# A change to a kernel

A Trainium2 kernel in Tile for eight cores. Each change is traced through the code before it is run; then its result is given, and at the end why.

## The inputs

From the reference program:

~~~python
kernel_name = 'mk_recurrent_d2_jaxref_r8_f25901'
~~~

The reference program's inputs, by name, type and shape, before any split over the cores:

~~~text
L0_attn_hidden_states: bfloat16 [4, 1024, 128]
L0_attn_w_q: bfloat16 [1024, 128]
L0_attn_w_k: bfloat16 [256, 128]
L0_attn_w_v: bfloat16 [256, 128]
L0_attn_w_o: bfloat16 [128, 1024]
L0_attn_w_kgen: bfloat16 [3, 128]
L0_attn_b_kgen: bfloat16 [3]
L0_attn_w_conv: bfloat16 [128, 1, 3]
L0_attn_b_conv: bfloat16 [128]
L0_ffn_Wr: bfloat16 [128, 8]
L0_ffn_br: bfloat16 [8]
L0_ffn_W1: bfloat16 [8, 128, 512]
L0_ffn_b1: bfloat16 [8, 512]
L0_ffn_W2: bfloat16 [8, 512, 128]
L0_ffn_b2: bfloat16 [8, 128]
L1_attn_Wqkv: bfloat16 [1536, 128]
L1_attn_Wo: bfloat16 [128, 512]
L1_ffn_router_w: bfloat16 [128, 16]
L1_ffn_router_b: bfloat16 [16]
L1_ffn_w1: bfloat16 [16, 128, 256]
L1_ffn_b1: bfloat16 [16, 256]
L1_ffn_w2: bfloat16 [16, 256, 128]
L1_ffn_b2: bfloat16 [16, 128]
~~~

## The kernel

This version passes the check below.

~~~python
import numpy as np
import ml_dtypes
import concourse.bass as bass
import concourse.tile as tile
from concourse import mybir
F32 = mybir.dt.float32
BF = mybir.dt.bfloat16
F16 = mybir.dt.float16
U32 = mybir.dt.uint32
AF = mybir.ActivationFunctionType
ALU = mybir.AluOpType
AX = mybir.AxisListType
ET = mybir.EngineType
RG = [list(range(8))]
NEG = -1e30
def input_shard_spec():
    return {"L0_attn_hidden_states": (("core_a", "core_b"), None, None)}
def _tables():
    eye = np.eye(128, dtype=np.float32)
    ind = (np.arange(128)[:, None] // 8 == np.arange(16)[None, :]).astype(np.float32)
    pos = np.arange(1024, dtype=np.float32)[:, None]
    div = np.exp(np.arange(0, 64, 2, dtype=np.float32) * np.float32(-np.log(10000.0) / 64))
    ang = pos * div
    pe = np.stack([np.sin(ang), np.cos(ang)], -1).reshape(1024, 64).astype(np.float32)
    peT = pe.reshape(4, 128, 2, 64).transpose(3, 0, 2, 1).reshape(64, 1024)
    pek = np.concatenate([peT, peT], 0)
    peq = np.stack([pek.reshape(128, 4, 2, 128)[:, :, hb].reshape(128, 512) / 8 for hb in range(2)])
    q = np.arange(128)
    masks = []
    for hb in range(2):
        tk = (2 * q[None, :] + np.arange(2)[:, None]).reshape(256)
        m = np.where(tk[None, :] <= 2 * q[:, None] + hb, 0.0, NEG).astype(np.float32)
        wide = np.concatenate([np.zeros((128, 768), np.float32), m], 1)
        mT = m.reshape(128, 2, 128).transpose(2, 1, 0).reshape(128, 256)
        masks.append(np.concatenate([wide, mT], 1))
    return dict(
        bfc=np.concatenate([eye, ind], 1).astype(ml_dtypes.bfloat16),
        idh=eye.astype(np.float16),
        c64=np.full((1, 8192), 64.0, np.float16),
        pek=pek.astype(np.float16),
        peq=peq.astype(np.float16),
        msk=np.stack(masks).astype(ml_dtypes.bfloat16),
    )
def kernel(tc, ins, outs):
    nc = tc.nc
    T = {k: nc.inline_tensor(v, name="tab_" + k) for k, v in _tables().items()}
    pid = nc.partition_id()
    hb = pid % 2
    r0 = (pid // 2) * 2
    with tc.sbuf_pool(name="sb", bufs=1) as sb, tc.sbuf_pool(name="wk", bufs=2) as wk, \
            tc.psum_pool(name="psS", bufs=2) as psS, tc.psum_pool(name="ps1", bufs=1) as ps1, \
            tc.tile_pool(name="dram", bufs=1, space=bass.MemoryType.DRAM) as dr:
        with nc.allow_low_precision(reason="16-bit operands for matmul"):
            _body(tc, nc, ins, outs[0], T, hb, r0, sb, wk, psS, ps1, dr)
def _body(tc, nc, ins, out, T, hb, r0, sb, wk, psS, ps1, dr):
    V, A, G, P, SP = nc.vector, nc.scalar, nc.gpsimd, nc.tensor, nc.sync
    A.preload_act_table_set("natural_log_exp_and_others")
    def S_tile(name="S", shape=(128, 1024), dt=F32):
        return psS.tile(list(shape), dt, name=name, tag="S")
    def mm(shape, dt=F32, name="mm"):
        return ps1.tile(shape, dt, name=name, tag="mm", bufs=2)
    def load(name, shape, src, eng=SP, dt=BF):
        t = sb.tile(shape, dt, name=name)
        eng.dma_start(out=t[:], in_=src)
        return t
    xs = sb.tile([128, 4, 2, 128], BF, name="xs")
    xv = ins["L0_attn_hidden_states"][0].rearrange("(Q p a) e -> p Q a e", Q=4, a=2)
    SP.dma_start(out=xs[:, 0:2], in_=xv[:, 0:2])
    A.dma_start(out=xs[:, 2:4], in_=xv[:, 2:4])
    idh = load("idh", [128, 128], T["idh"][:, :], A, F16)
    bfc = load("bfc", [128, 144], T["bfc"][:, :])
    idb = bfc[:, 0:128]
    ind = bfc[:, 128:144]
    stg = wk.tile([128, 4096], BF, name="stg", tag="E", bufs=4)
    wq_n = stg[:, 0:1024].rearrange("p (c e) -> p c e", c=8)
    A.dma_start(out=wq_n, in_=ins["L0_attn_w_q"][:, :].rearrange("(p c) e -> p c e", c=8))
    wkv_n = stg[:, 1024:1536].rearrange("p (s c e) -> p s c e", s=2, c=2)
    SP.dma_start(out=wkv_n[:, 0], in_=ins["L0_attn_w_k"][:, :].rearrange("(p c) e -> p c e", c=2))
    SP.dma_start(out=wkv_n[:, 1], in_=ins["L0_attn_w_v"][:, :].rearrange("(p c) e -> p c e", c=2))
    wconv = load("wconv", [128, 3], ins["L0_attn_w_conv"][:, :, :].rearrange("e o k -> e (o k)"), A)
    bconv = load("bconv", [128, 1], ins["L0_attn_b_conv"][:].rearrange("(e o) -> e o", o=1), A)
    wkgen = load("wkgen", [128, 3], ins["L0_attn_w_kgen"][:, :].rearrange("k e -> e k"))
    bkgen = load("bkgen", [128, 3], ins["L0_attn_b_kgen"][:].partition_broadcast(128))
    Wr = load("Wr", [128, 8], ins["L0_ffn_Wr"][:, :])
    br = load("br", [128, 8], ins["L0_ffn_br"][:].partition_broadcast(128))
    ones = sb.tile([128, 512], F16, name="ones")
    V.memset(ones[:], 1.0)
    epsb = sb.tile([128, 1], F32, name="epsb")
    V.memset(epsb[:], 1e-5)
    mhalf = sb.tile([128, 1], F32, name="mhalf")
    V.memset(mhalf[:], -0.5)
    zer = sb.tile([1, 512], F16, name="zer")
    G.memset(zer[:], 0.0)
    xnT = sb.tile([128, 1026], F16, name="xnT")
    G.memset(xnT[:, 0:1], 0.0)
    G.memset(xnT[:, 1025:1026], 0.0)
    for i in range(6):
        wu = S_tile("wu", [128, 512])
        P.matmul(wu[:], lhsT=ones[:, 0:128], rhs=ones[:], start=True, stop=True)
    def rstd_of(var, n, name):
        t = wk.tile([128, n], F32, name=name + "_l")
        A.activation(t[:], var, AF.Ln, bias=epsb[:])
        r = wk.tile([128, n], F32, name=name + "_r")
        A.activation(r[:], t[:], AF.Exp, scale=-0.5)
        return r
    xn = stg[:, 2048:3072].bitcast(F16).rearrange("p (i e) -> p i e", i=8)
    mv = wk.tile([128, 8, 2], F32, name="mv")
    rss = []
    for h in range(2):
        for i in range(4 * h, 4 * h + 4):
            st = wk.tile([128, 6], F32, name="st", bufs=4)
            V.bn_stats(out=st[:], in_=xs[:, i // 2, i % 2])
            V.bn_aggr(out=mv[:, i], in_=st[:])
        rss.append(rstd_of(mv[:, 4 * h:4 * h + 4, 1], 4, "ln0"))
    wqT = sb.tile([128, 1024], BF, name="wqT")
    wkD = sb.tile([128, 4, 2, 64], BF, name="wkD")
    wvT = sb.tile([128, 256], BF, name="wvT")
    tk = mm([128, 4, 128], BF, name="tk")
    for s in range(2):
        for c in range(2):
            P.transpose(tk[:, 2 * s + c], wkv_n[:, s, c], idb)
    for u in range(2):
        A.copy(out=wkD[:, :, u, :].rearrange("e g (m c) -> e c g m", c=2),
               in_=tk[:, 0:2].rearrange("e c (g m) -> e c g m", g=4))
    for h in range(2):
        for i in range(4 * h, 4 * h + 4):
            V.tensor_scalar(out=xn[:, i], in0=xs[:, i // 2, i % 2], scalar1=mv[:, i, 0:1],
                            scalar2=rss[h][:, i - 4 * h:i - 4 * h + 1], op0=ALU.subtract, op1=ALU.mult)
        tp = S_tile("tpx", [128, 4, 128], F16)
        for a in range(4):
            P.transpose(tp[:, a], xn[:, 4 * h + a], idh[:])
        (V.tensor_copy if h else A.copy)(
            out=xnT[:, 1 + 512 * h:513 + 512 * h].rearrange("e (Q p a) -> e Q a p", Q=2, a=2),
            in_=tp[:].rearrange("e (Q a) p -> e Q a p", Q=2))
    for c0 in range(0, 8, 4):
        tq = mm([128, 4, 128], BF, name="tq")
        for c in range(4):
            P.transpose(tq[:, c], wq_n[:, c0 + c], idb)
        A.copy(out=wqT[:].rearrange("e (p c) -> e c p", c=8)[:, c0:c0 + 4], in_=tq[:])
    A.copy(out=wvT[:].rearrange("e (p c) -> e c p", c=2), in_=tk[:, 2:4])
    wcf = sb.tile([128, 4], F32, name="wcf")
    G.tensor_copy(out=wcf[:, 0:3], in_=wconv[:])
    G.tensor_copy(out=wcf[:, 3:4], in_=bconv[:])
    dg = sb.tile([128, 3, 128], BF, name="dg")
    for j in range(3):
        G.tensor_scalar(out=dg[:, j], in0=idb, scalar1=wcf[:, j:j + 1], scalar2=None, op0=ALU.mult)
    wkr = sb.tile([128, 11], F32, name="wkr")
    G.tensor_copy(out=wkr[:, 0:3], in_=wkgen[:])
    G.tensor_copy(out=wkr[:, 3:11], in_=Wr[:])
    xown = xnT[:, 1:1025].rearrange("e (n b) -> e b n", b=2)[:, bass.ds(hb, 1), :]
    hT = sb.tile([128, 1024], F16, name="hT")
    for h in range(2):
        cp = S_tile("cp", [128, 512])
        for j in range(3):
            P.matmul(cp[:], lhsT=dg[:, j], rhs=xnT[:, 512 * h + j:512 * h + j + 512], start=(j == 0), stop=(j == 2))
        if h == 0:
            A.activation(hT[:, 0:512], cp[:], AF.Identity, bias=wcf[:, 3:4])
        else:
            V.tensor_scalar(out=hT[:, 512:1024], in0=cp[:], scalar1=wcf[:, 3:4], scalar2=None, op0=ALU.add)
    hown = hT[:].rearrange("e (n b) -> e b n", b=2)[:, bass.ds(hb, 1), :]
    cps = mm([128, 1])
    for i in range(8):
        P.matmul(cps[:], lhsT=xn[:, i], rhs=ones[:, 0:1], start=(i == 0), stop=(i == 7))
    ctxb = sb.tile([128, 128], F32, name="ctxb")
    V.tensor_scalar(out=ctxb[:], in0=cps[:].to_broadcast([128, 128]), scalar1=1.0 / 1024, scalar2=None, op0=ALU.mult)
    gps = mm([128, 11])
    P.matmul(gps[:], lhsT=ctxb[:], rhs=wkr[:], start=True, stop=True)
    dyn = sb.tile([128, 3], F32, name="dyn")
    V.tensor_tensor(out=dyn[:], in0=gps[:, 0:3], in1=bkgen[:], op=ALU.add)
    sc = sb.tile([128, 8], F32, name="sc")
    V.tensor_tensor(out=sc[:], in0=gps[:, 3:11], in1=br[:], op=ALU.add)
    A.activation(dyn[:], dyn[:], AF.Exp, scale=-1.0)
    V.tensor_scalar(out=dyn[:], in0=dyn[:], scalar1=1.0, scalar2=None, op0=ALU.add)
    V.reciprocal(out=dyn[:], in_=dyn[:])
    gt = sb.tile([128, 1], F32, name="gt")
    V.tensor_reduce(out=gt[:], in_=dyn[:], axis=AX.X, op=ALU.add)
    gsq = sb.tile([128, 1], F32, name="gsq")
    V.tensor_scalar(out=gsq[:], in0=gt[:], scalar1=gt[:], scalar2=1.0 / 72, op0=ALU.mult, op1=ALU.mult)
    gv = sb.tile([128, 1], F32, name="gv")
    V.tensor_scalar(out=gv[:], in0=gt[:], scalar1=1.0 / (3 * (16.0 + 1e-9)), scalar2=None, op0=ALU.mult)
    qT = sb.tile([128, 8, 512], F16, name="qT")
    kT = sb.tile([128, 4, 1024], F16, name="kT")
    va = sb.tile([128, 8, 256], F16, name="va")
    def qk_first():
        kp = S_tile("kp")
        for h in range(2):
            P.matmul(kp[:, 512 * h:512 * h + 512], lhsT=wkD[:, 0].rearrange("e u d -> e (u d)"),
                     rhs=hT[:, 512 * h:512 * h + 512], start=True, stop=True)
        A.copy(out=kT[:, 0], in_=kp[:])
        qp = S_tile("qp")
        for u in range(2):
            P.matmul(qp[:, 512 * u:512 * u + 512], lhsT=wqT[:, 128 * u:128 * u + 128], rhs=hown, start=True, stop=True)
        V.tensor_scalar(out=qT[:, 0:2], in0=qp[:].rearrange("p (u n) -> p u n", u=2), scalar1=gsq[:], scalar2=None, op0=ALU.mult)
    def k_piece(g, h):
        kp = mm([128, 512], name="kq")
        P.matmul(kp[:], lhsT=wkD[:, g].rearrange("e u d -> e (u d)"),
                 rhs=hT[:, 512 * h:512 * h + 512], start=True, stop=True)
        (A.copy if g == 1 else V.tensor_copy)(out=kT[:, g, 512 * h:512 * h + 512], in_=kp[:])
    def q_piece(g, u):
        qp = mm([128, 512], name="kq")
        P.matmul(qp[:], lhsT=wqT[:, 256 * g + 128 * u:256 * g + 128 * u + 128], rhs=hown, start=True, stop=True)
        V.tensor_scalar(out=qT[:, 2 * g + u], in0=qp[:], scalar1=gsq[:], scalar2=None, op0=ALU.mult)
    def v_piece(g):
        vp = mm([128, 2, 256])
        for u in range(2):
            P.matmul(vp[:, u], lhsT=hT[:, 2 * g + u::8], rhs=wvT[:], start=True, stop=True)
        V.tensor_scalar(out=va[:, 2 * g:2 * g + 2], in0=vp[:], scalar1=gv[:], scalar2=None, op0=ALU.mult)
    m8 = sb.tile([128, 8], F32, name="m8")
    V.max(out=m8[:], in_=sc[:])
    i8 = sb.tile([128, 8], U32, name="i8")
    V.max_index(out=i8[:], in_max=m8[:], in_values=sc[:])
    ex = SP.value_load(i8[0:1, 0:1], min_val=0, max_val=7)
    W1s = load("W1s", [128, 512], ins["L0_ffn_W1"][bass.ds(ex, 1)].rearrange("o h f -> (o h) f"))
    W2s = load("W2s", [128, 4, 128], ins["L0_ffn_W2"][bass.ds(ex, 1)].rearrange("o (p c) h -> (o p) c h", c=4))
    b1r = load("b1r", [1, 512], ins["L0_ffn_b1"][bass.ds(ex, 1)])
    b2r = load("b2r", [1, 128], ins["L0_ffn_b2"][bass.ds(ex, 1)])
    stg2 = wk.tile([128, 4096], BF, name="stg2", tag="E", bufs=4)
    wo_n = stg2[:, 0:1024]
    SP.dma_start(out=wo_n, in_=ins["L0_attn_w_o"][:, :])
    wo1_n = stg2[:, 1024:1536]
    SP.dma_start(out=wo1_n, in_=ins["L1_attn_Wo"][:, :])
    wl1 = stg2[:, 1536:3072].rearrange("p (c e) -> p c e", c=12)
    for hh in range(2):
        for q in range(3):
            SP.dma_start(
                out=wl1[64 * hh:64 * hh + 64, 4 * q:4 * q + 4],
                in_=ins["L1_attn_Wqkv"][:, :].rearrange("(x h s d) e -> h s d x e", h=2, s=3, d=64)[hh, q])
    pek = load("pek", [128, 1024], T["pek"][:, :], dt=F16)
    peq = load("peq", [128, 512], T["peq"][bass.ds(hb, 1)].rearrange("o d n -> (o d) n"), dt=F16)
    msk = load("msk", [128, 1280], T["msk"][bass.ds(hb, 1)].rearrange("o d n -> (o d) n"))
    rw = load("rw", [128, 16], ins["L1_ffn_router_w"][:, :])
    rb = load("rb", [1, 16], ins["L1_ffn_router_b"][:].rearrange("(o e) -> o e", o=1))
    b1n = load("b1n", [16, 256], ins["L1_ffn_b1"][:, :])
    b2n = load("b2n", [16, 128], ins["L1_ffn_b2"][:, :])
    w1 = load("w1", [128, 16, 256], ins["L1_ffn_w1"][:, :, :].rearrange("g h i -> h g i"))
    w2 = load("w2", [128, 16, 2, 128], ins["L1_ffn_w2"][:, :, :].rearrange("g (p c) h -> p g c h", c=2))
    sg = sb.tile([128, 512], F32, name="sg")
    g0s = sb.tile([128, 512], F32, name="g0s")
    hm0 = sb.tile([128, 4, 512], F16, name="hm0")
    b1s = sb.tile([128, 4], F32, name="b1s")
    xo = sb.tile([128, 4, 128], BF, name="xo")
    def silu_steps(g, s):
        def a():
            A.activation(s, g, AF.Exp, scale=-1.0)
            V.tensor_scalar(out=s, in0=s, scalar1=1e18, scalar2=None, op0=ALU.min)
        def b():
            A.activation(s, s, AF.Ln, bias=1.0)
        def c():
            A.activation(s, s, AF.Exp, scale=-1.0)
            V.tensor_tensor(out=s, in0=g, in1=s, op=ALU.mult)
        return a, b, c
    def ffn0_pieces():
        st = {}
        def bias():
            b1p = mm([128, 4])
            for c in range(4):
                P.matmul(b1p[:, c:c + 1], lhsT=b1r[:, c::4], rhs=ones[0:1, 0:1], start=True, stop=True)
            V.tensor_copy(out=b1s[:], in_=b1p[:])
        def up(c):
            fp = mm([128, 512])
            P.matmul(fp[:], lhsT=W1s[:, c::4], rhs=xown, start=True, stop=True)
            V.tensor_scalar(out=hm0[:, c], in0=fp[:], scalar1=b1s[:, c:c + 1], scalar2=0.0, op0=ALU.add, op1=ALU.max)
        def down(Q):
            if Q % 2 == 0:
                st["g"] = mm([128, 2, 128])
            gq = st["g"][:, Q % 2]
            for c in range(4):
                P.matmul(gq, lhsT=hm0[:, c, 128 * Q:128 * Q + 128], rhs=W2s[:, c], start=(c == 0), stop=False)
            P.matmul(gq, lhsT=ones[0:1, 0:128], rhs=b2r[:], start=False, stop=True)
            if Q % 2 == 1:
                V.tensor_copy(out=g0s[:, 128 * (Q - 1):128 * (Q + 1)], in_=st["g"][:].rearrange("p j e -> p (j e)"))
        return [bias] + [lambda c=c: up(c) for c in range(4)] + [lambda Q=Q: down(Q) for Q in range(4)]
    G.tensor_copy(out=xo[:], in_=xs[:].rearrange("p Q a e -> p a Q e")[:, bass.ds(hb, 1)].rearrange("p o Q e -> p (o Q) e"))
    woT = sb.tile([128, 8, 128], BF, name="woT")
    wl1T = sb.tile([128, 3, 4, 128], BF, name="wl1T")
    wo1T = sb.tile([128, 4, 128], BF, name="wo1T")
    b1T = sb.tile([128, 2, 16], F32, name="b1T")
    def late_pieces():
        def wo(c0):
            t = mm([128, 4, 128], BF, name="tw")
            for c in range(4):
                P.transpose(t[:, c], wo_n[:, 128 * (c0 + c):128 * (c0 + c) + 128], idb)
            V.tensor_copy(out=woT[:, c0:c0 + 4], in_=t[:])
        def wl(q):
            t = mm([128, 4, 128], BF, name="tw")
            for c in range(4):
                P.transpose(t[:, c], wl1[:, 4 * q + c], idb)
            if q == 0:
                V.tensor_scalar(out=wl1T[:, q], in0=t[:], scalar1=0.125, scalar2=None, op0=ALU.mult)
            else:
                V.tensor_copy(out=wl1T[:, q], in_=t[:])
        def w1o():
            t = mm([128, 4, 128], BF, name="tw")
            for c in range(4):
                P.transpose(t[:, c], wo1_n[:, 128 * c:128 * c + 128], idb)
            V.tensor_copy(out=wo1T[:], in_=t[:])
        def b1():
            t = mm([128, 2, 16], BF, name="tb")
            for c in range(2):
                P.transpose(t[:, c], b1n[:, c::2], idb[0:16, 0:16])
            V.tensor_copy(out=b1T[:], in_=t[:])
        return [lambda: wo(0), lambda: wo(4), lambda: wl(0), lambda: wl(1), lambda: wl(2), w1o, b1]
    x1 = sb.tile([128, 4, 128], F32, name="x1")
    xnj = sb.tile([128, 4, 128], F16, name="xnj")
    xp = sb.tile([128, 4, 2, 128], F16, name="xp")
    kP = sb.tile([128, 4, 1024], F16, name="kP")
    ka = sb.tile([65, 8, 1024], F16, name="ka")
    SP.dma_start(out=ka[64:65].rearrange("p h n -> p (h n)"), in_=T["c64"][:, :])
    qP = sb.tile([128, 4, 4, 128], F16, name="qP")
    qa = sb.tile([65, 4, 8, 128], F16, name="qa")
    v1 = sb.tile([128, 8, 8, 65], F16, name="v1")
    G.memset(v1[:, :, :, 64:65], 1.0)
    ceh = sb.tile([128, 4, 16], F16, name="ceh")
    ceT = sb.tile([16, 4, 128], F16, name="ceT")
    g1 = sb.tile([128, 512], F32, name="g1")
    sl = sb.tile([128, 512], F32, name="sl")
    def exchange(src, dst):
        with tc.collective(replica_groups=RG, shared_outs=[dst], sems=1) as cc:
            (recv,) = cc.sems
            inc = cc.remote_dma_broadcast_einops(dst, src, remote_sem=recv, repeat="R p f -> S p R f")
            cc.wait_inc(recv, inc, acquire=[dst])
    oTs = {}
    Es, Ws, avs, rbcs, mvs = {}, {}, {}, {}, {}
    def l0_score(n, ip):
        Q, g = n // 4, n % 4
        if ip == 0:
            Es[n] = wk.tile([128, 2, 8, 256], BF, name="E", tag="E", bufs=4)
        E = Es[n]
        S = S_tile()
        Sv = S[:].rearrange("p (h i q) -> p h i q", h=2, i=2)
        for i in range(2):
            for hh in range(2):
                P.matmul(Sv[:, hh, i], lhsT=kT[64 * hh:64 * hh + 64, g, 2 * ip + i::8],
                         rhs=qT[64 * hh:64 * hh + 64, 2 * g:2 * g + 2, 128 * Q:128 * Q + 128], start=True, stop=True)
        A.activation(E[:, :, 2 * ip:2 * ip + 2, :], Sv, AF.Exp)
    def l0_den(n):
        E = Es[n]
        dn = ps1.tile([128, 4, 16], F32, name="dn", tag="dt")
        for hh in range(2):
            for u in range(2):
                for i in range(8):
                    P.matmul(dn[:, 2 * hh + u], lhsT=E[:, hh, i, 128 * u:128 * u + 128], rhs=ind, start=(i == 0), stop=(i == 7))
        rr = wk.tile([128, 64], BF, name="rr")
        V.reciprocal(out=rr[:], in_=dn[:].rearrange("p a c -> p (a c)"))
        rbc = wk.tile([128, 4, 128], BF, name="rbc")
        G.tensor_copy(out=rbc[:].rearrange("p a (c k) -> p (a c) k", k=8), in_=rr[:, :, None].to_broadcast([128, 64, 8]))
        rbcs[n] = rbc
    def l0_weight(n):
        E = Es.pop(n)
        rbc = rbcs.pop(n)
        rt = ps1.tile([128, 4, 128], BF, name="rt", tag="dt")
        for a in range(4):
            P.transpose(rt[:, a], rbc[:, a], idb)
        W = E[:].bitcast(F16)
        rv = rt[:].rearrange("p (h a) q -> p h (a q)", h=2)[:, :, None, :].to_broadcast([128, 2, 4, 256])
        for k in range(2):
            V.tensor_tensor(out=W[:, :, 4 * k:4 * k + 4], in0=E[:, :, 4 * k:4 * k + 4], in1=rv, op=ALU.mult)
        Ws[n] = W
    def l0_av(n, half):
        Q, g = n // 4, n % 4
        if Q not in oTs:
            oTs[Q] = wk.tile([128, 8, 128], F16, name="oT")
        W = Ws[n]
        if half == 0:
            avs[n] = ps1.tile([128, 256], F32, name="av", tag="av")
        av = avs[n]
        for i in range(4 * half, 4 * half + 4):
            for hh in range(2):
                P.matmul(av[64 * hh:64 * hh + 64, :], lhsT=va[:, i, 64 * g:64 * g + 64], rhs=W[:, hh, i], start=(i == 0), stop=(i == 7))
        if half == 1:
            V.tensor_copy(out=oTs[Q][:, 2 * g:2 * g + 2].rearrange("p u q -> p (u q)"), in_=av[:])
            Ws.pop(n), avs.pop(n)
    def l0_tail(Q):
        oT = oTs.pop(Q)
        s0 = ps1.tile([128, 128], F32, name="s0", tag="av")
        for pr in range(8):
            P.matmul(s0[:], lhsT=oT[:, pr], rhs=woT[:, pr], start=(pr == 0), stop=(pr == 7))
        t = wk.tile([128, 128], F32, name="t0")
        V.tensor_tensor(out=t[:], in0=s0[:], in1=sg[:, 128 * Q:128 * Q + 128], op=ALU.mult)
        V.tensor_tensor(out=x1[:, Q], in0=t[:], in1=xo[:, Q], op=ALU.add)
        st = wk.tile([128, 6], F32, name="st", bufs=4)
        V.bn_stats(out=st[:], in_=x1[:, Q])
        mv2 = wk.tile([128, 2], F32, name="mv2")
        V.bn_aggr(out=mv2[:], in_=st[:])
        ve = wk.tile([128, 1], F32, name="ve")
        G.tensor_scalar(out=ve[:], in0=mv2[:, 1:2], scalar1=1e-5, scalar2=None, op0=ALU.add)
        rs2 = wk.tile([128, 1], F32, name="rs2")
        G.tensor_tensor(out=rs2[:], in0=ve[:], in1=mhalf[:], op=ALU.pow)
        xn2 = wk.tile([128, 128], F16, name="xn2")
        V.tensor_scalar(out=xn2[:], in0=x1[:, Q], scalar1=mv2[:, 0:1], scalar2=rs2[:], op0=ALU.subtract, op1=ALU.mult)
        mvs[Q] = xn2
    def l0_send(Q):
        xn2 = mvs.pop(Q)
        t = ps1.tile([128, 128], F16, name="tx2", tag="av")
        P.transpose(t[:], xn2[:], idh[:])
        V.tensor_copy(out=xnj[:, Q], in_=t[:])
        allx = wk.tile([128, 8, 128], F16, name="allx")
        exchange(xnj[:, Q], allx[:])
        G.tensor_copy(out=xp[:, Q], in_=allx[:, bass.ds(r0, 2), :])
    def qkv_pieces(Q):
        cols = slice(256 * Q, 256 * Q + 256)
        def k(x):
            t = mm([128, 2, 256])
            for y in range(2):
                P.matmul(t[:, y], lhsT=wl1T[:, 1, 2 * x + y], rhs=xp[:, Q].rearrange("e b k -> e (b k)"), start=True, stop=True)
            V.tensor_tensor(out=kP[:, 2 * x:2 * x + 2, cols], in0=t[:],
                            in1=pek[:, cols][:, None, :].to_broadcast([128, 2, 256]), op=ALU.add)
            if x == 1:
                for hh in range(2):
                    SP.dma_start(out=ka[0:64, hh::2, cols], in_=kP[64 * hh:64 * hh + 64, :, cols])
        def q():
            t = mm([128, 4, 128])
            for y in range(4):
                P.matmul(t[:, y], lhsT=wl1T[:, 0, y], rhs=xnj[:, Q], start=True, stop=True)
            V.tensor_tensor(out=qP[:, Q], in0=t[:],
                            in1=peq[:, 128 * Q:128 * Q + 128][:, None, :].to_broadcast([128, 4, 128]), op=ALU.add)
            for hh in range(2):
                SP.dma_start(out=qa[0:64, Q, hh::2], in_=qP[64 * hh:64 * hh + 64, Q])
        def v(b):
            t = mm([128, 8, 64])
            P.matmul(t[:], lhsT=xp[:, Q, b], rhs=wl1T[:, 2].rearrange("e x f -> e (x f)"), start=True, stop=True)
            V.tensor_copy(out=v1[:, 2 * Q + b, :, 0:64], in_=t[:])
        return [q, lambda: k(0), lambda: k(1), lambda: v(0), lambda: v(1)]
    def max_pieces(Q):
        mx = sb.tile([128, 8], F32, name="mx%d" % Q)
        nk = 256 * (Q + 1)
        def piece(h2, c0):
            n = min(512, nk - c0)
            ss = [mm([128, 512], name="s1") for hh in range(2)]
            for hh in range(2):
                P.matmul(ss[hh][:, 0:n], lhsT=qP[64 * hh:64 * hh + 64, Q, h2], rhs=kP[64 * hh:64 * hh + 64, h2, c0:c0 + n],
                         start=True, stop=True)
            for hh in range(2):
                h = 2 * h2 + hh
                s = ss[hh]
                if c0 + n == nk:
                    jk = wk.tile([128, 512], BF, name="jk")
                    V.tensor_tensor_reduce(out=jk[:, 0:n], in0=s[:, 0:n], in1=msk[:, 1024 - n:1024], scale=1.0,
                                           scalar=(mx[:, h:h + 1] if c0 else -3e38), op0=ALU.add, op1=ALU.max,
                                           accum_out=mx[:, h:h + 1])
                else:
                    V.tensor_reduce(out=mx[:, h:h + 1], in_=s[:, 0:n], axis=AX.X, op=ALU.max)
        def rows():
            mh = wk.tile([128, 8], F16, name="mh")
            V.tensor_scalar(out=mh[:], in0=mx[:], scalar1=-1.0 / 64, scalar2=None, op0=ALU.mult)
            t = mm([8, 128], F16, name="mt")
            P.transpose(t[:], mh[:], idh[:])
            mr = wk.tile([8, 128], F16, name="mr")
            V.tensor_copy(out=mr[:], in_=t[:])
            SP.dma_start(out=qa[64:65, Q], in_=mr[:])
        return [lambda h2=h2, c0=c0: piece(h2, c0) for h2 in range(4) for c0 in range(0, nk, 512)] + [rows]
    def l1_attn(Q, hooks=()):
        hooks = list(hooks)
        nb = 2 * Q + 2
        hs = max(1, 8 // nb)
        o1 = wk.tile([128, 8, 64], F16, name="o1")
        for h0 in range(0, 8, 4):
            av = ps1.tile([128, 4, 65], F32, name="av1", tag="mm" if h0 else "av", bufs=2 if h0 else 1)
            for ha in range(h0, h0 + 4, hs):
                S = S_tile()
                Sv = S[:].rearrange("p (x q) -> p x q", q=128)
                for y in range(hs):
                    h = ha + y
                    for kb in range(nb):
                        dg_ = kb >= 2 * Q
                        P.matmul(Sv[:, y * nb + kb], lhsT=ka[:, h, 128 * kb:128 * kb + 128], rhs=qa[:, Q, h],
                                 start=True, stop=not dg_)
                        if dg_:
                            P.matmul(Sv[:, y * nb + kb], lhsT=idb,
                                     rhs=msk[:, 1024 + 128 * (kb - 2 * Q):1152 + 128 * (kb - 2 * Q)], start=False, stop=True)
                E1 = wk.tile([128, 8, 128], F16, name="E1", bufs=3)
                A.activation(E1[:, 0:hs * nb], Sv[:, 0:hs * nb], AF.Exp)
                if hooks:
                    hooks.pop(0)()
                for y in range(hs):
                    h = ha + y
                    for kb in range(nb):
                        P.matmul(av[:, h - h0], lhsT=E1[:, y * nb + kb], rhs=v1[:, kb, h], start=(kb == 0), stop=(kb == nb - 1))
            rc = wk.tile([128, 4], F32, name="rc")
            V.reciprocal(out=rc[:], in_=av[:, :, 64])
            V.tensor_tensor(out=o1[:, h0:h0 + 4], in0=av[:, :, 0:64], in1=rc[:, :, None].to_broadcast([128, 4, 64]), op=ALU.mult)
        t = mm([128, 4, 128], F16, name="ot")
        for x in range(4):
            P.transpose(t[:, x], o1[:, 2 * x:2 * x + 2].rearrange("p h d -> p (h d)"), idh[:])
        oT1 = wk.tile([128, 4, 128], F16, name="oT1")
        V.tensor_copy(out=oT1[:], in_=t[:])
        s1 = sb.tile([128, 128], F32, name="s1_%d" % Q)
        sp = mm([128, 128])
        for x in range(4):
            P.matmul(sp[:], lhsT=oT1[:, x], rhs=wo1T[:, x], start=(x == 0), stop=(x == 3))
        V.tensor_copy(out=s1[:], in_=sp[:])
        return s1
    def l1_router(Q0, n):
        lg = mm([128, n, 16], name="lg")
        for j in range(n):
            P.matmul(lg[:, j], lhsT=xnj[:, Q0 + j], rhs=rw[:], start=True, stop=False)
            P.matmul(lg[:, j], lhsT=ones[0:1, 0:128], rhs=rb[:], start=False, stop=True)
        lgs = wk.tile([128, n, 16], F32, name="lgs%d" % n)
        V.tensor_copy(out=lgs[:], in_=lg[:])
        t8 = wk.tile([128, n, 8], F32, name="t8%d" % n)
        for j in range(n):
            V.max(out=t8[:, j], in_=lgs[:, j])
        ce = wk.tile([128, n, 16], F32, name="ce%d" % n)
        V.tensor_tensor(out=ce[:], in0=lgs[:], in1=t8[:, :, 0:1].to_broadcast([128, n, 16]), op=ALU.subtract)
        A.activation(ce[:], ce[:], AF.Exp)
        for j in range(n):
            V.scalar_tensor_tensor(out=ce[:, j], in0=lgs[:, j], scalar=t8[:, j, 3:4], in1=ce[:, j], op0=ALU.is_ge, op1=ALU.mult)
        sm = wk.tile([128, n], F32, name="sm%d" % n)
        V.tensor_reduce(out=sm[:], in_=ce[:], axis=AX.X, op=ALU.add)
        V.reciprocal(out=sm[:], in_=sm[:])
        V.tensor_tensor(out=ceh[:, Q0:Q0 + n], in0=ce[:], in1=sm[:, :, None].to_broadcast([128, n, 16]), op=ALU.mult)
        t = mm([16, n, 128], F16, name="ct")
        for j in range(n):
            P.transpose(t[:, j], ceh[:, Q0 + j], idh[:])
        V.tensor_copy(out=ceT[:, Q0:Q0 + n], in_=t[:])
        if n > 1:
            cd = dr.tile([16, n * 128], F16, name="cd")
            SP.dma_start(out=cd[:, :], in_=ceT[:, Q0:Q0 + n].rearrange("e j q -> e (j q)"))
            cbs = []
            for e0 in range(0, 16, 8):
                cb = wk.tile([128, 4096], F16, name="cb", tag="E", bufs=4)
                (SP if e0 == 0 else G).dma_start(out=cb[:, 0:8 * n * 128],
                                                 in_=cd[e0:e0 + 8, :].rearrange("e q -> (e q)").partition_broadcast(128))
                cbs.append(cb[:, 0:8 * n * 128].rearrange("p (e q) -> p e q", e=8))
            return cbs
        cb = sb.tile([128, 16, 128], F16, name="cb3")
        for e0 in range(0, 16, 4):
            t = mm([128, 4, 128], F16, name="cbp")
            for e in range(4):
                P.transpose(t[:, e], ceh[:, Q0, e0 + e:e0 + e + 1].to_broadcast([128, 128]), idh[:])
            V.tensor_copy(out=cb[:, e0:e0 + 4], in_=t[:])
        return cb
    def l1_ffn(cbA, cbB):
        fa = ps1.tile([128, 4, 128], F32, name="fa", tag="dt")
        P.matmul(fa[:].rearrange("p j e -> p (j e)"), lhsT=zer[0:1, 0:128], rhs=zer[0:1, 0:512], start=True, stop=False)
        for j in range(4):
            P.matmul(fa[:, j], lhsT=ceT[:, j], rhs=b2n[:], start=False, stop=False)
        xm = xnj[:].rearrange("e j p -> e (j p)")
        hgs = []
        for e in range(16):
            if e % 4 == 0 and e < 8:
                hgs.append(wk.tile([128, 4, 2, 512], F16, name="hg", tag="E", bufs=4))
            hp = S_tile("hp")
            hv = hp[:].rearrange("p (c q) -> p c q", c=2)
            hg = hgs[e // 4][:, e % 4] if e < 8 else wk.tile([128, 2, 512], F16, name="hg2", tag="hg", bufs=4)[:]
            for c in range(2):
                P.matmul(hv[:, c], lhsT=w1[:, e, c::2], rhs=xm, start=True, stop=True)
            for c in range(2):
                A.activation(hg[:, c], hv[:, c], AF.Gelu, bias=b1T[:, c, e:e + 1])
            (G if e % 2 else V).tensor_tensor(out=hg[:, :, 0:384], in0=hg[:, :, 0:384],
                                              in1=cbA[e // 8][:, e % 8][:, None, :].to_broadcast([128, 2, 384]), op=ALU.mult)
            V.tensor_tensor(out=hg[:, :, 384:512], in0=hg[:, :, 384:512],
                            in1=cbB[:, e][:, None, :].to_broadcast([128, 2, 128]), op=ALU.mult)
            for c in range(2):
                for j in range(4):
                    P.matmul(fa[:, j], lhsT=hg[:, c, 128 * j:128 * j + 128], rhs=w2[:, e, c],
                             start=False, stop=(e == 15 and c == 1 and j == 3))
        V.tensor_copy(out=g1[:], in_=fa[:].rearrange("p j e -> p (j e)"))
    def finish(Q0, n, s1s):
        x2 = sb.tile([128, n, 128], BF, name="x2_%d" % n)
        for j in range(n):
            t = wk.tile([128, 128], F32, name="t0")
            V.tensor_tensor(out=t[:], in0=s1s[j][:], in1=sl[:, 128 * (Q0 + j):128 * (Q0 + j) + 128], op=ALU.mult)
            V.tensor_tensor(out=x2[:, j], in0=t[:], in1=x1[:, Q0 + j], op=ALU.add)
        aot = wk.tile([128, 4096], BF, name="ao%d" % n, tag="E", bufs=4)
        ao = aot[:, 0:1024 * n].rearrange("p (r j e) -> p r j e", r=8, j=n)
        exchange(x2[:].rearrange("p j e -> p (j e)"), aot[:, 0:1024 * n].rearrange("p (r f) -> p r f", r=8))
        k = 0
        for b in range(4):
            for j in range(n):
                (SP if k % 2 == 0 or n > 1 else A).dma_start(
                    out=out[b, 256 * (Q0 + j):256 * (Q0 + j) + 256].rearrange("(p a) e -> p a e", a=2),
                    in_=ao[:, 2 * b:2 * b + 2, j])
                k += 1
    with tc.manual_schedule(engines={ET.Activation}):
        qk_first()
        for h in range(2):
            k_piece(1, h)
        silu0 = silu_steps(g0s[:], sg[:])
        with tc.manual_schedule(engines={ET.PE}):
            l0_score(0, 0)
            fills = [(0, f) for f in [lambda: q_piece(1, 0), lambda: q_piece(1, 1)] + [lambda g=g: v_piece(g) for g in range(4)]]
            for g in (2, 3):
                fills += [(0, f) for f in [lambda g=g: k_piece(g, 0), lambda g=g: k_piece(g, 1), lambda g=g: q_piece(g, 0), lambda g=g: q_piece(g, 1)]]
            fills += [(2, f) for f in ffn0_pieces()]
            fills += [(3, f) for f in late_pieces()]
            for Q in (0, 1):
                fills += [(4 * Q + 9, f) for f in qkv_pieces(Q)]
                fills += [(4 * Q + 10, f) for f in max_pieces(Q)]
            for n in range(18):
                for k in range(4):
                    t = 4 * n + k + 1
                    if t < 64:
                        l0_score(t // 4, t % 4)
                    if k == 0 and 1 <= n <= 16:
                        l0_den(n - 1)
                    if k == 3 and 1 <= n <= 16:
                        l0_weight(n - 1)
                    if k in (1, 2) and n >= 2:
                        l0_av(n - 2, k - 1)
                    if k == 3 and n >= 5 and n % 4 == 1:
                        l0_tail((n - 5) // 4)
                    if k == 3 and n >= 6 and n % 4 == 2:
                        l0_send((n - 6) // 4)
                    if (n, k) in ((4, 2), (5, 0), (5, 2)):
                        silu0[{(4, 2): 0, (5, 0): 1, (5, 2): 2}[n, k]]()
                    m = 3 if n == 0 else 2 if n == 1 else 1
                    while m and fills and fills[0][0] <= n:
                        fills.pop(0)[1]()
                        m -= 1
            assert not fills, len(fills)
        for f in qkv_pieces(2) + max_pieces(2):
            f()
        l0_send(3)
        s1s = [l1_attn(0)]
        cbA = l1_router(0, 3)
        s1s.append(l1_attn(1))
        s1s.append(l1_attn(2))
        cbB = l1_router(3, 1)
        for f in qkv_pieces(3) + max_pieces(3):
            f()
        l1_ffn(cbA, cbB)
        s1s.append(l1_attn(3, silu_steps(g1[:], sl[:])))
        finish(0, 3, s1s)
        finish(3, 1, s1s[3:])
~~~

## The check

Each version is built for the chip and then run in the instruction-level simulator with its race detector on. The run must end, and the outputs must be finite and agree with the reference within bounds. A version can fail by a data race, a semaphore race, a deadlock, NaN or inf, wrong values, a read of memory that it has not written, or a refusal by the build. The simulator fills memory that was never written with NaN and refuses most reads of bytes that still belong to an earlier tile. Tile gives a tile its slot at its first write; tiles of one tag take their slots in the order in which the code first writes them, while other ready work may be reordered; a deadlock over slots is found when the kernel is built. The race detector takes semaphore waits and drains, with what follows from them, as order. Queue order serves between TensorE's matmuls and transposes, except in the row-tile case below; on another engine it does not order a compute instruction's write after an earlier compute instruction's read, whatever the distance. It also counts as data races, when nothing orders them, two engines on one PSUM bank and 32-partition quadrant, reads included; two matmuls from different row tiles of one tiling mode into one bank and quadrant; and two Pool instructions in which different Q7 cores both read or both write the same 16 partitions, the cores being counted from each operand's start partition. A wait on an engine's compute instruction covers its earlier compute instructions. Most reads of SBUF or PSUM bytes last written under another tensor's name are refused, padding included.

## Change 1, to the kernel above

~~~diff
--- before.py
+++ after.py
@@ -335,7 +335,7 @@
         A.activation(E[:, :, 2 * ip:2 * ip + 2, :], Sv, AF.Exp)
     def l0_den(n):
         E = Es[n]
-        dn = ps1.tile([128, 4, 16], F32, name="dn", tag="dt")
+        dn = ps1.tile([128, 4, 16], F32, name="dn", tag="da")
         for hh in range(2):
             for u in range(2):
                 for i in range(8):
@@ -348,7 +348,7 @@
     def l0_weight(n):
         E = Es.pop(n)
         rbc = rbcs.pop(n)
-        rt = ps1.tile([128, 4, 128], BF, name="rt", tag="dt")
+        rt = ps1.tile([128, 4, 128], BF, name="rt", tag="rt")
         for a in range(4):
             P.transpose(rt[:, a], rbc[:, a], idb)
         W = E[:].bitcast(F16)
@@ -362,7 +362,7 @@
             oTs[Q] = wk.tile([128, 8, 128], F16, name="oT")
         W = Ws[n]
         if half == 0:
-            avs[n] = ps1.tile([128, 256], F32, name="av", tag="av")
+            avs[n] = ps1.tile([128, 256], F32, name="av", tag="da")
         av = avs[n]
         for i in range(4 * half, 4 * half + 4):
             for hh in range(2):
@@ -372,7 +372,7 @@
             Ws.pop(n), avs.pop(n)
     def l0_tail(Q):
         oT = oTs.pop(Q)
-        s0 = ps1.tile([128, 128], F32, name="s0", tag="av")
+        s0 = mm([128, 128], name="s0")
         for pr in range(8):
             P.matmul(s0[:], lhsT=oT[:, pr], rhs=woT[:, pr], start=(pr == 0), stop=(pr == 7))
         t = wk.tile([128, 128], F32, name="t0")
@@ -391,7 +391,7 @@
         mvs[Q] = xn2
     def l0_send(Q):
         xn2 = mvs.pop(Q)
-        t = ps1.tile([128, 128], F16, name="tx2", tag="av")
+        t = mm([128, 128], F16, name="tx2")
         P.transpose(t[:], xn2[:], idh[:])
         V.tensor_copy(out=xnj[:, Q], in_=t[:])
         allx = wk.tile([128, 8, 128], F16, name="allx")
@@ -455,7 +455,7 @@
         hs = max(1, 8 // nb)
         o1 = wk.tile([128, 8, 64], F16, name="o1")
         for h0 in range(0, 8, 4):
-            av = ps1.tile([128, 4, 65], F32, name="av1", tag="mm" if h0 else "av", bufs=2 if h0 else 1)
+            av = ps1.tile([128, 4, 65], F32, name="av1", tag="mm" if h0 else "da", bufs=2 if h0 else 1)
             for ha in range(h0, h0 + 4, hs):
                 S = S_tile()
                 Sv = S[:].rearrange("p (x q) -> p x q", q=128)
@@ -531,7 +531,7 @@
             V.tensor_copy(out=cb[:, e0:e0 + 4], in_=t[:])
         return cb
     def l1_ffn(cbA, cbB):
-        fa = ps1.tile([128, 4, 128], F32, name="fa", tag="dt")
+        fa = ps1.tile([128, 4, 128], F32, name="fa", tag="rt")
         P.matmul(fa[:].rearrange("p j e -> p (j e)"), lhsT=zer[0:1, 0:128], rhs=zer[0:1, 0:512], start=True, stop=False)
         for j in range(4):
             P.matmul(fa[:, j], lhsT=ceT[:, j], rhs=b2n[:], start=False, stop=False)
@@ -583,7 +583,7 @@
             for g in (2, 3):
                 fills += [(0, f) for f in [lambda g=g: k_piece(g, 0), lambda g=g: k_piece(g, 1), lambda g=g: q_piece(g, 0), lambda g=g: q_piece(g, 1)]]
             fills += [(2, f) for f in ffn0_pieces()]
-            fills += [(3, f) for f in late_pieces()]
+            fills += [(2, f) for f in late_pieces()]
             for Q in (0, 1):
                 fills += [(4 * Q + 9, f) for f in qkv_pieces(Q)]
                 fills += [(4 * Q + 10, f) for f in max_pieces(Q)]
@@ -596,18 +596,19 @@
                         l0_den(n - 1)
                     if k == 3 and 1 <= n <= 16:
                         l0_weight(n - 1)
-                    if k in (1, 2) and n >= 2:
-                        l0_av(n - 2, k - 1)
-                    if k == 3 and n >= 5 and n % 4 == 1:
-                        l0_tail((n - 5) // 4)
-                    if k == 3 and n >= 6 and n % 4 == 2:
-                        l0_send((n - 6) // 4)
-                    if (n, k) in ((4, 2), (5, 0), (5, 2)):
-                        silu0[{(4, 2): 0, (5, 0): 1, (5, 2): 2}[n, k]]()
-                    m = 3 if n == 0 else 2 if n == 1 else 1
+                    if k in (2, 3) and n >= 2:
+                        l0_av(n - 2, k - 2)
+                    if k == 1 and n >= 6 and n % 4 == 2:
+                        l0_tail((n - 6) // 4)
+                    if k == 1 and n >= 7 and n % 4 == 3:
+                        l0_send((n - 7) // 4)
+                    if n == 5 and k < 3:
+                        silu0[k]()
+                    m = 3 if n == 0 else 2 if n == 1 else 0 if k == 0 else 1
                     while m and fills and fills[0][0] <= n:
                         fills.pop(0)[1]()
                         m -= 1
+            l0_tail(3)
             assert not fills, len(fills)
         for f in qkv_pieces(2) + max_pieces(2):
             f()
~~~

### Trace

1. The hunks, in order.
 - `dn` moves from tag "dt" to "da"; `rt` moves from "dt" to its own tag "rt".
 - `av` in `l0_av` moves from "av" to "da".
 - `s0` in `l0_tail` and `t` in `l0_send` become `mm` tiles (tag "mm", 2 slots).
 - `av1` for h0=0 moves from "av" to "da"; `fa` moves from "dt" to "rt".
 - `late_pieces` become ready at n=2 instead of n=3.
 - In the loop: `l0_av` moves to k=2,3; `l0_tail` to n=6,10,14 at k=1; `l0_send` to n=7,11,15 at k=1; `silu0` to n=5, k=0,1,2. Fills become 0 at k=0 for n>=2. `l0_tail(3)` is added after the loop.

2. PSUM space. `S_tile` is [128,1024] F32, 4 KiB, two banks, two slots: 4 banks. "mm" takes 2, "da" 1 and "rt" 1, which makes 8, the Trainium skill's count per partition. No "dt" or "av" tag remains. Largest tile in "da" is `av1`, 4*65*4 = 1040 B; in "rt" it is `fa`, 2048 B. Each fits one bank.

3. Signature check. `mm(shape, dt=F32, name="mm")` accepts `mm([128, 128], name="s0")` and `mm([128, 128], F16, name="tx2")`. The F16 transpose output keeps the dtype of its input `xn2`.

4. Does one slot of "da" suffice for `dn` and `av`? Middle trip n=6: k=0 runs `l0_den(5)`, whose `dn` is filled and read by `V.reciprocal`, its last reader. k=2 runs `l0_av(4, 0)`, which opens `av`; k=3 runs `l0_av(4, 1)`, which ends with `V.tensor_copy(out=oTs[Q]...`. The next `dn` comes at n=7, k=0. No "da" tile is opened between k=2 and k=3, since `l0_weight` now uses "rt". First trip: n=1 has only `dn`; n=2 has `dn(1)` then `av(0)`. Last: n=16 has `dn(15)` and `av(14)`; n=17 has only `av(15)`. Lifetimes never nest.

5. "rt": `rt` opens and is read by both `tensor_tensor` calls inside `l0_weight`, at k=3. `fa` comes after all 16 of them, and no further "rt" tile exists. Its long life in `l1_ffn` blocks nobody.

6. "mm" nesting. A fill that leaves an `mm` tile open between calls is `down`, with `st["g"]`. With three fills per n from n=2: n=2 runs bias, up0, up1; n=3 runs up2, up3, down0; n=4 runs down1, down2, down3. The first `s0` is at n=6, so none falls between a pair. `max_pieces` takes both `ss` tiles and reads them inside one call, so a shift of slot parity still leaves two different banks for the two row tiles. `s0` is read by the multiply with `sg`, `tx2` by the copy into `xnj`, each within its own call.

7. Fill count. Readiness 0: 2+4+8 = 14. Readiness 2: 9+7 = 16. Q=0: 5 at n=9 and 5 at n=10. Q=1: 5 at n=13, 5 at n=14. n=0 takes 12, n=1 takes the remaining 2. From n=2, three each: the 16 end at n=7, k=1. n=9..12 take 3, 3, 3, 1; n=13..16 take 3, 3, 3, 1. `assert not fills` holds with n=17 idle.

8. Written before read? `g0s` ends with down3 at n=4, k=3; `silu0[0]` is at n=5, k=0, `silu0[2]` at n=5, k=2; `sg` is read by `l0_tail(0)` at n=6, k=1. `wo(0)` and `wo(4)` run at n=5, k=1 and 2, before that tail reads `woT`. `wl(0)` is n=5, k=3; `wl(1)`, `wl(2)`, `w1o` are n=6; `b1` is n=7; `qkv_pieces(0)` starts at n=9. `xp[:, 0]` is filled by `l0_send(0)` at n=7, `xp[:, 1]` at n=11 before n=13, `xp[:, 2]` at n=15 before the post-loop pieces. `l0_send(3)` follows the added `l0_tail(3)`, so `mvs.pop(3)` finds its entry.

9. `oT`. Group Q ends with `l0_av(4Q+3, 1)` at n=4Q+5, k=3, and its tail is at n=4Q+6, k=1, before `l0_av(4Q+4, 0)` at k=2 creates the next `oT`. For Q=3 the last half is n=17, k=3, and the added tail follows.

10. Tag "E", 4 slots, is the subtle place: does moving `l0_av` one step later starve a first write? `stg` is freed by the early transposes and the `cps` matmuls, while `stg2` stays until `w1o` at n=6, k=3. So the live set before E3 is `stg2`, E0, E1, E2. E3 is first written by the activation of t=12, at n=2, k=3. `W = E[:].bitcast(F16)` keeps E0 alive until `l0_av(0, 1)`, formerly at k=2 and now at n=2, k=3, after that score in PE order. The activation must therefore wait for PE work written later.

11. Can that close a cycle? After the t=12 matmuls the PE, whose order is fixed, does `l0_weight(1)` and `l0_av(0, 1)`. The first needs `rbc` of E1 from `l0_den(1)` at k=0 (Vector and Pool) and the "rt" slot, freed when `l0_weight(0)` has been multiplied. The multiply reads E1, complete since t=7. The second needs W0 and `va`. None of these needs the t=12 activation, nor any activation after it. The t=12 matmuls need the S slot of t=10, whose activation precedes. The PE thus reaches `l0_av(0, 1)`, E0 is released, and the activation goes.

12. Later trips of the same wait. E4 at n=3, k=3 needs E1, released by `l0_av(1, 1)` in the same k; E5 at n=4 needs E2, likewise. The next score, t=17 at n=4, k=0, needs the S slot of t=15, already activated. At n=5, `silu0` sits on the fixed Activation order after t=21, and needs only fills from n<=4. After `stg2` goes, a fourth slot eases this. The first write order E3, E4, ... is the code order. The delay costs overlap only.

13. Races on the shared banks. A "da" or "mm" reuse puts a TensorE write after a Vector or Activation read of the old tile; the slot release waits on that reader, so bank access by two engines is ordered. `dn`, `av`, `av1` and `s0` contract over 128 partitions, so no new row-tile pair arises. In `av` the two `start=True` groups go to partitions 0-63 and 64-127; the Trainium skill clears written-bits per bank and quadrant, so they stay apart.

14. After the loop. `l0_tail(3)`'s `s0` precedes the `qkv_pieces(2)` tiles in "mm"; `tx2` follows `max_pieces(2)`; `av1` at h0=0 takes "da" once `av(15)` is copied. No tile is held for a later-coded one. `xn2` and `allx`, two slots each, are still used once per Q, and the exchanges keep their order 0,1,2,3 on every core.

15. Weighing. The riskiest new access is the first write of E3, which waits for a PE instruction issued after its own scores; the two free S slots and the independence of `l0_weight(1)` and `l0_av(0, 1)` from it close that. Nothing else is left open, so a pass is forecast.

Verdict before the run: it passes the check (chance of passing: 88 in 100).

### Result

The version passed the check.

## Why change 1 passed

A near version read memory that it had not written, or went out of bounds:

~~~text
concourse.bass_interp.WorkerFailure: Worker process crashed during simulation: 1 (exit code 1), 2 (exit code 1), 3 (exit code 1), 4 (exit code 1), 5 (exit code 1), 6 (exit code 1), 7 (exit code 1), 8 (exit code 1)
Worker 1 raised RuntimeError: Attempt to read data for sbuf tensor g0s_337 (id: 67) accessed memory that's partially uninitialized
(The other workers' errors are in this exception's `raised`, and on stderr.)
~~~

From that version to this one:

~~~diff
--- before.py
+++ after.py
@@ -603,6 +603,6 @@
                     if k == 1 and n >= 7 and n % 4 == 3:
                         l0_send((n - 7) // 4)
-                    if (n, k) in ((4, 2), (5, 0), (5, 2)):
-                        silu0[{(4, 2): 0, (5, 0): 1, (5, 2): 2}[n, k]]()
+                    if n == 5 and k < 3:
+                        silu0[k]()
                     m = 3 if n == 0 else 2 if n == 1 else 0 if k == 0 else 1
                     while m and fills and fills[0][0] <= n:
~~~

The tight place is when `g0s` is read against when the fills write it. Fills now stop at k=0 from n=2 on, which leaves three per n. From n=2 the order is bias, up 0, up 1; then up 2, up 3, down 0; then at n=4 down 1 at k=1, down 2 at k=2 and down 3 at k=3. `down` copies only on odd Q: down 1 writes `g0s` columns 0 to 255, and down 3 writes columns 256 to 511.

`if n == 5 and k < 3: silu0[k]()` puts the first full read of `g0s` at n=5, k=0, after both copies. The near version kept `(4, 2): 0`. Its call stands at n=4, k=2, before that k's fill, so `A.activation(s, g, AF.Exp, scale=-1.0)` read all 512 columns with only the first 256 written. That fits the message's `g0s_337` "partially uninitialized".

Before the change four fills per n put down 3 at n=4, k=0, which protected the old entry. The check's text gives the deciding rule: a read of unwritten memory fails. Under Tile's own waits a tile's writer must therefore be written earlier in the code, as Tile makes no read wait for a write that comes later.

On a chip. No chip run of this version is shown, and a pass in the simulator leaves that open.

The trace in hindsight. The forecast was right. Steps 7 and 8 decided it: three fills per n, down 3 at n=4, k=3, and `silu0[0]` at n=5, k=0; the near version's message agrees with that count from the other side. One phrase in step 15 is false: "the two free S slots". The t=12 scores fill one S slot until their activation, so at most one is free; the code needs none, because no `S_tile` is opened between those scores and `l0_av(0, 1)`, and the argument of step 11 stands. The pass settles the doubt of steps 10 to 12, that the later `l0_av` could close a cycle over the four "E" slots, and the "da" sharing of step 4, for this build and simulator.

To carry over. When a change lowers how many queued pieces run per step, recount the step at which the last writer of each tile runs, and compare it with every reader pinned to a fixed step, counting the order of reader and fill within one step.
